# A change to a kernel

A Trainium2 kernel in Tile for eight cores. Each change is traced through the code before it is run; then its result is given, and at the end why.

## The inputs

From the reference program:

~~~python
kernel_name = 'mk_prb_d1_jaxref_r8_b5fa3d'
~~~

The reference program's inputs, by name, type and shape, before any split over the cores:

~~~text
L0_attn_x: bfloat16 [16, 256, 256]
L0_attn_gamma: bfloat16 [256]
L0_attn_beta: bfloat16 [256]
L0_attn_W1: bfloat16 [128, 256]
L0_attn_b1: bfloat16 [128]
L0_attn_W2: bfloat16 [64, 128]
L0_attn_b2: bfloat16 [64]
L0_attn_W3: bfloat16 [1, 64]
L0_attn_b3: bfloat16 [1]
L0_attn_Wqkv: bfloat16 [192, 256]
L0_attn_bqkv: bfloat16 [192]
L0_attn_Wout: bfloat16 [256, 64]
L0_attn_bout: bfloat16 [256]
L0_ffn_router: bfloat16 [256, 8]
L0_ffn_w_up_gate: bfloat16 [8, 256, 352]
L0_ffn_w_down: bfloat16 [8, 176, 256]
L0_ffn_shared_w_up_gate: bfloat16 [256, 1408]
L0_ffn_shared_w_down: bfloat16 [704, 256]
~~~

## The kernel

This version passes the check below.

~~~python
import concourse.bass as bass
from concourse import mybir
F32 = mybir.dt.float32
F16 = mybir.dt.float16
BF = mybir.dt.bfloat16
U16 = mybir.dt.uint16
ALU = mybir.AluOpType
AF = mybir.ActivationFunctionType
AX = mybir.AxisListType
EPS = 1e-5
CAP = 1280
NEG = -3.0e38
def input_shard_spec():
    return {"L0_attn_x": (("core_a", "core_b", "hbm"), None, None)}
def kernel(tc, ins, outs):
    nc = tc.nc
    V, S, G, T, Y = nc.vector, nc.scalar, nc.gpsimd, nc.tensor, nc.sync
    x = ins["L0_attn_x"]
    out = outs[0]
    groups = [list(range(8))]
    from contextlib import ExitStack
    es = ExitStack()
    C = es.enter_context(tc.sbuf_pool(name="const", bufs=1))
    W = es.enter_context(tc.sbuf_pool(name="work", bufs=2))
    PP = es.enter_context(tc.psum_pool(name="pp", bufs=2))
    PM = es.enter_context(tc.psum_pool(name="pm", bufs=3))
    PSM = es.enter_context(tc.psum_pool(name="psm", bufs=1))
    def col(name, n=128):
        return C.tile([n, 1], F32, name=name)
    xt = C.tile([128, 4, 256], BF, name="xt")
    xf = x[:, :, :].rearrange("b (h p) d -> p (b h) d", p=128)
    w1 = C.tile([128, 256], BF, name="w1")
    gb = C.tile([128, 2, 2], BF, name="gb")
    b1b = C.tile([128, 1], BF, name="b1b")
    b2b = C.tile([128, 1], BF, name="b2b")
    b3b = C.tile([128, 1], BF, name="b3b")
    w3b = C.tile([128, 1], BF, name="w3b")
    w2 = C.tile([64, 128], BF, name="w2")
    Y.dma_start(out=xt[:, 0, :], in_=xf[:, 0, :])
    S.dma_start(out=xt[:, 1, :], in_=xf[:, 1, :])
    Y.dma_start(out=w1[:], in_=ins["L0_attn_W1"][:, :])
    with nc.allow_non_contiguous_dma("tiny vectors"):
        S.dma_start(out=gb[:, 0, :], in_=ins["L0_attn_gamma"][:].rearrange("(a p) -> p a", p=128))
        Y.dma_start(out=b1b[:], in_=ins["L0_attn_b1"][:].unsqueeze(1))
        Y.dma_start(out=w2[:], in_=ins["L0_attn_W2"][:, :])
        S.dma_start(out=xt[:, 2:4, :], in_=xf[:, 2:4, :])
        for h in range(2):
            Y.dma_start(out=b2b[64 * h:64 * h + 64, :], in_=ins["L0_attn_b2"][:].unsqueeze(1))
        for h in range(2):
            Y.dma_start(out=w3b[64 * h:64 * h + 64, :], in_=ins["L0_attn_W3"][:, :].rearrange("a b -> b a"))
        Y.dma_start(out=b3b[:], in_=ins["L0_attn_b3"][:].partition_broadcast(128))
        Y.dma_start(out=gb[:, 1, :], in_=ins["L0_attn_beta"][:].rearrange("(a p) -> p a", p=128))
    rt = C.tile([128, 2, 8], BF, name="rt")
    Y.dma_start(out=rt[:], in_=ins["L0_ffn_router"][:, :].rearrange("(a p) e -> p a e", p=128))
    NF = 2112
    wg = C.tile([128, 2, NF], BF, name="wg")
    wu = C.tile([128, 2, NF], BF, name="wu")
    wd = C.tile([128, 17, 256], BF, name="wd")
    wug = ins["L0_ffn_w_up_gate"]
    sug = ins["L0_ffn_shared_w_up_gate"]
    for a in range(2):
        Y.dma_start(out=wg[:, a, 1408:NF], in_=sug[128 * a:128 * a + 128, 0:704])
        Y.dma_start(out=wu[:, a, 1408:NF], in_=sug[128 * a:128 * a + 128, 704:1408])
    wqkv = C.tile([64, 3, 256], BF, name="wqkv")
    Y.dma_start(out=wqkv[:], in_=ins["L0_attn_Wqkv"][:, :].rearrange("(t f) d -> f t d", f=64))
    bkv = C.tile([128, 3, 4], BF, name="bkv")
    with nc.allow_non_contiguous_dma("tiny vectors"):
        for g in range(8):
            Y.dma_start(
                out=bkv[16 * g:16 * g + 16, :, :],
                in_=ins["L0_attn_bqkv"][:].rearrange("(t s c) -> s t c", t=3, s=16))
    wo = C.tile([128, 2, 64], BF, name="wo")
    Y.dma_start(out=wo[:], in_=ins["L0_attn_Wout"][:, :].rearrange("(a p) k -> p a k", p=128))
    bo = C.tile([128, 256], BF, name="bo")
    Y.dma_start(out=bo[:], in_=ins["L0_attn_bout"][:].partition_broadcast(128))
    for a in range(2):
        Y.dma_start(out=wg[:, a, 0:1408].rearrange("p (e i) -> p e i", e=8),
                    in_=wug[:, 128 * a:128 * a + 128, 0:176].rearrange("e p i -> p e i"))
        Y.dma_start(out=wu[:, a, 0:1408].rearrange("p (e i) -> p e i", e=8),
                    in_=wug[:, 128 * a:128 * a + 128, 176:352].rearrange("e p i -> p e i"))
    Y.dma_start(out=wd[:, 0:11, :],
                in_=ins["L0_ffn_w_down"][:, :, :].rearrange("e i d -> (e i) d").rearrange("(t p) d -> p t d", p=128))
    Y.dma_start(out=wd[:, 11:16, :],
                in_=ins["L0_ffn_shared_w_down"][0:640, :].rearrange("(t p) d -> p t d", p=128))
    Y.dma_start(out=wd[0:64, 16, :], in_=ins["L0_ffn_shared_w_down"][640:704, :])
    PEe = mybir.EngineType.PE
    pe_order = ExitStack()
    pe_order.enter_context(tc.manual_schedule(engines={PEe}))
    act_order = ExitStack()
    act_order.enter_context(tc.manual_schedule(engines={mybir.EngineType.Activation}))
    setup = tc.manual_schedule(engines={mybir.EngineType.DVE, mybir.EngineType.Pool})
    setup.__enter__()
    ones = C.tile([128, 128], F32, name="ones")
    V.memset(ones[:], 1.0)
    wrm = C.tile([128, 512], BF, name="wrm")
    V.memset(wrm[:], 0.0)
    dum = C.tile([128, 1], F32, name="dum")
    S.activation(out=dum[:], in_=ones[:, 0:1], func=AF.Sqrt)
    idf = C.tile([128, 128], F32, name="idf")
    G.affine_select(out=idf[:], in_=ones[:], pattern=[[-1, 128]], compare_op=ALU.is_equal,
                    fill=0.0, base=0, channel_multiplier=1)
    idb = C.tile([128, 128], BF, name="idb")
    V.tensor_copy(out=idb[:], in_=idf[:])
    i2 = C.tile([128, 64], F16, name="i2")
    id16 = C.tile([128, 128], F16, name="id16")
    nid16 = C.tile([128, 128], F16, name="nid16")
    gmask = C.tile([128, 128], F16, name="gmask")
    ndiag = C.tile([128, 2, 256], F32, name="ndiag")
    one256 = W.tile([128, 256], F32, name="one256", tag="xh")
    onesb = C.tile([128, 128], BF, name="onesb")
    rtri = C.tile([128, 8, 8], F32, name="rtri")
    ltri = C.tile([128, 128], BF, name="ltri")
    wqz = C.tile([128, 2, 4, 240], F16, name="wqz")
    b3 = col("b3")
    V.tensor_copy(out=i2[0:64, :], in_=idf[0:64, 0:64])
    V.tensor_copy(out=i2[64:128, :], in_=idf[64:128, 64:128])
    V.tensor_copy(out=id16[:], in_=idf[:])
    V.tensor_scalar(out=nid16[:], in0=idf[:], scalar1=-1.0, scalar2=None, op0=ALU.mult)
    V.memset(one256[:], 1.0)
    V.memset(onesb[:], 1.0)
    gbf = C.tile([128, 2, 2], F32, name="gbf")
    for ih in range(2):
        G.affine_select(out=ndiag[:, ih, :], in_=one256[:], pattern=[[-1, 256]], compare_op=ALU.not_equal,
                        fill=0.0, base=128 * ih, channel_multiplier=1)
    gm1 = W.tile([128, 128], F32, name="gm1", tag="gm1", bufs=1)
    G.affine_select(out=gm1[:], in_=ones[:], pattern=[[-16, 8], [0, 16]], compare_op=ALU.is_ge,
                    fill=0.0, base=0, channel_multiplier=1)
    G.affine_select(out=gmask[:], in_=gm1[:], pattern=[[16, 8], [0, 16]], compare_op=ALU.is_ge,
                    fill=0.0, base=15, channel_multiplier=-1)
    G.affine_select(out=ltri[:], in_=ones[:], pattern=[[1, 128]], compare_op=ALU.is_gt,
                    fill=0.0, base=0, channel_multiplier=-1)
    G.affine_select(out=rtri[:].rearrange("p a b -> p (a b)"), in_=ones[:, 0:64], pattern=[[1, 8], [-1, 8]],
                    compare_op=ALU.is_gt, fill=0.0, base=0, channel_multiplier=0)
    G.tensor_copy(out=gbf[:, 0, :], in_=gb[:, 0, :])
    b1 = col("b1"); G.tensor_copy(out=b1[:], in_=b1b[:])
    G.memset(wqz[:], 0.0)
    b2 = col("b2"); G.tensor_copy(out=b2[:], in_=b2b[:])
    w3 = C.tile([128, 2], F16, name="w3")
    G.memset(w3[:], 0.0)
    G.tensor_copy(out=w3[0:64, 0:1], in_=w3b[0:64, :])
    pool_last = G.tensor_copy(out=w3[64:128, 1:2], in_=w3b[64:128, :])
    def warm(k):
        ps = PP.tile([128, 1024], F32, name="pwarm", tag="pp")
        for _ in range(k):
            T.matmul(out=ps[:, 0:512], lhsT=wrm[:, 0:128], rhs=wrm[:], start=True, stop=True)
    def mm(name, p=128, n=512, dt=F32):
        return PM.tile([p, n], dt, name=name, tag="mm")
    xht = C.tile([128, 2, 512], F32, name="xht")
    hneg = C.tile([128, 512], F32, name="hneg")
    hd = C.tile([128, 512, 2], F16, name="hd")
    u16 = C.tile([128, 512], F16, name="u16")
    c16 = C.tile([128, 512], F16, name="c16")
    mv = C.tile([128, 4, 2], F32, name="mv")
    rat = C.tile([128, 4], F32, name="rat")
    rp = C.tile([128, 2, 2, 2], F32, name="rp")
    sq = C.tile([128, 2, 2, 2], F32, name="sq")
    w1g = C.tile([128, 2, 128], F32, name="w1g")
    w2t = C.tile([128, 128], F16, name="w2t")
    w2n = C.tile([128, 64], F16, name="w2n")
    anchors = []
    def ln(b):
        st = W.tile([128, 2, 6], F32, name="st", tag="st")
        ve = W.tile([128, 2, 2], F32, name="ve", tag="ve")
        for v in range(2):
            u = 2 * b + v
            V.bn_stats(out=st[:, v, :], in_=xt[:, u, :])
            V.bn_aggr(out=mv[:, u, :], in_=st[:, v, :])
        m_ = mv[:, 2 * b:2 * b + 2, :]
        V.tensor_scalar(out=ve[:, :, 0:1], in0=m_[:, :, 1:2], scalar1=EPS, scalar2=None, op0=ALU.add)
        V.tensor_scalar(out=ve[:, :, 1:2], in0=m_[:, :, 1:2], scalar1=1.0 + EPS,
                        scalar2=EPS * EPS, op0=ALU.mult, op1=ALU.add)
        yield
        S.activation(out=sq[:, b], in_=ve[:], func=AF.Sqrt)
        V.reciprocal(out=rp[:, b], in_=sq[:, b])
        yield
        xh = W.tile([128, 2, 256], F32, name="xh", tag="xh")
        ps = mm(f"pxh{b}")
        for v in range(2):
            u = 2 * b + v
            V.tensor_scalar(out=xh[:, v, :], in0=xt[:, u, :], scalar1=mv[:, u, 0:1], scalar2=rp[:, b, v, 1:2],
                            op0=ALU.subtract, op1=ALU.mult)
            for a in range(2):
                T.transpose(out=ps[:, 256 * a + 128 * v:256 * a + 128 * v + 128],
                            in_=xh[:, v, 128 * a:128 * a + 128], identity=idf[:])
        yield
        bc = slice(256 * b, 256 * b + 256)
        V.tensor_copy(out=xht[:, 0, bc], in_=ps[:, 0:256])
        S.activation(out=xht[:, 1, bc], in_=ps[:, 256:512], func=AF.Copy)
        yield
        ps = mm(f"ph{b}", n=256)
        for a in range(2):
            T.matmul(out=ps[:], lhsT=w1g[:, a, :], rhs=xht[:, a, bc], start=(a == 0), stop=(a == 1))
        anchors.append(S.activation(out=u16[:, bc], in_=ps[:], func=AF.Identity, bias=b1[:], scale=1.0))
        anchors.append(V.tensor_scalar(out=hneg[:, bc], in0=ps[:], scalar1=-1.0, scalar2=None, op0=ALU.mult))
    def hid2(b):
        bc = slice(256 * b, 256 * b + 256)
        S.activation(out=hd[:, bc, :], in_=hneg[:, bc].unsqueeze(2).broadcast_to([128, 256, 2]), func=AF.Copy,
                     scale=-1.0)
        yield
        ps = mm(f"pc{b}", n=256)
        T.matmul(out=ps[:], lhsT=w2t[:], rhs=u16[:, bc], start=True, stop=True)
        S.activation(out=c16[:, bc], in_=ps[:], func=AF.Identity, bias=b2[:], scale=1.0)
    g0 = ln(0)
    next(g0)
    warm(5)
    next(g0)
    ps = mm("pw1", dt=BF, n=1024)
    for a in range(2):
        T.transpose(out=ps[:, 128 * a:128 * a + 128], in_=w1[:, 128 * a:128 * a + 128], identity=idb[:])
    for a in range(2):
        S.activation(out=w1g[:, a, :], in_=ps[:, 128 * a:128 * a + 128], func=AF.Copy, scale=gbf[:, 0, a:a + 1])
    warm(3)
    next(g0)
    warm(1)
    next(g0)
    for _ in g0:
        pass
    ps = mm("pw2", dt=BF, n=1024)
    T.transpose(out=ps[:, 0:64], in_=w2[:], identity=idb[0:64, 0:64])
    S.activation(out=w2t[:].rearrange("p (a f) -> p a f", a=2),
                 in_=ps[:, 0:64].unsqueeze(1).broadcast_to([128, 2, 64]), func=AF.Copy)
    S.activation(out=w2n[:], in_=ps[:, 0:64], func=AF.Copy, scale=-1.0)
    for _ in hid2(0):
        pass
    setup.__exit__(None, None, None)
    for a_ in (anchors[0], anchors[1], pool_last):
        es.enter_context(tc.issue_after(getattr(a_, "ins", a_)))
    def rows_ts(b, j0, pat):
        pt = W.tile([128, 8, 256], F16, name="pt", tag="pt", bufs=6)
        bc = slice(256 * b, 256 * b + 256)
        for rr, e in enumerate(pat):
            j = 256 * b + j0 + rr
            if e == "A":
                S.activation(out=pt[:, rr, :], in_=u16[:, bc], func=AF.Relu, bias=hneg[:, j:j + 1], scale=1.0)
            else:
                (G if e == "P" else V).tensor_scalar(out=pt[:, rr, :], in0=u16[:, bc], scalar1=hneg[:, j:j + 1],
                                                     scalar2=0.0, op0=ALU.add, op1=ALU.max)
        return pt
    def rows_s(c0, n, j0, nj):
        pt = W.tile([128, nj, n], F16, name="pts", tag="pts", bufs=4)
        G.tensor_tensor(out=pt[:], in0=u16[:, c0:c0 + n].unsqueeze(1).broadcast_to([128, nj, n]),
                        in1=hd[:, j0:j0 + nj, 0:1].broadcast_to([128, nj, n]), op=ALU.subtract)
        return pt
    def rows_s2(pt):
        V.tensor_scalar(out=pt[:], in0=pt[:], scalar1=0.0, scalar2=None, op0=ALU.max)
        return pt
    def rows_tt(c0, n, j0, nj):
        pt = W.tile([128, nj, n], F16, name="pt", tag="pt", bufs=6)
        V.tensor_tensor(
            out=pt[:].rearrange("p j (i c) -> p j i c", c=2),
            in0=u16[:, c0:c0 + n].rearrange("p (i c) -> p i c", c=2).unsqueeze(1).broadcast_to([128, nj, n // 2, 2]),
            in1=hd[:, j0:j0 + nj, :].unsqueeze(2).broadcast_to([128, nj, n // 2, 2]), op=ALU.min)
        return pt
    def layer2(pt, n, c0=None):
        m = 512 // n
        pp = PP.tile([128, 1024], F32, name="pp", tag="pp")
        ptv = pt[:].rearrange("p (s t) i -> p t s i", t=2)
        if c0 is not None:
            for bk in range(2):
                for t in range(2):
                    T.matmul(out=pp[64 * t:64 * t + 64, 512 * bk:512 * bk + 512], lhsT=i2[64 * bk:64 * bk + 64, :],
                             rhs=c16[64 * bk:64 * bk + 64, c0:c0 + n].unsqueeze(1).broadcast_to([64, m, n]),
                             start=True, stop=False)
        for bk in range(2):
            for t in range(2):
                T.matmul(out=pp[64 * t:64 * t + 64, 512 * bk:512 * bk + 512],
                         lhsT=w2t[:, 0:64] if c0 is None else w2n[:],
                         rhs=ptv[:, t, m * bk:m * bk + m, :], start=(c0 is None), stop=True)
        q = W.tile([128, 1024], F16, name="q", tag="q", bufs=5)
        if c0 is None:
            S.activation(out=q[:], in_=pp[:], func=AF.Relu, bias=b2[:], scale=1.0)
        else:
            S.activation(out=q[:], in_=pp[:], func=AF.Relu)
        return q
    def layer3(q, n, simp, j0, ih=0):
        for c in range(8):
            if n == 256:
                dst = simp[:, c % 2, j0 + 2 * (c // 2):j0 + 2 * (c // 2) + 2]
            else:
                dst = simp[:, ih, j0 + 2 * c:j0 + 2 * c + 2]
            T.matmul(out=dst, lhsT=q[:, 128 * c:128 * c + 128], rhs=w3[:], start=True, stop=True)
    base = C.tile([128, 4, 256], F32, name="base")
    xn0 = C.tile([128, 4, 256], BF, name="xn0")
    x0tb = C.tile([128, 2, 512], BF, name="x0tb")
    bcf = C.tile([128, 2, 4], F32, name="bcf")
    call = C.tile([128, 8, 8], F32, name="call")
    ee = C.tile([128, 4, 8], F32, name="ee")
    pos = C.tile([128, 4, 8], F32, name="pos")
    def x0():
        for u in range(4):
            V.tensor_scalar(out=xn0[:, u, :], in0=xt[:, u, :], scalar1=mv[:, u, 0:1],
                            scalar2=rp[:, u // 2, u % 2, 0:1], op0=ALU.subtract, op1=ALU.mult)
        rr = rp[:, :, :, 0:1].rearrange("p a b c -> p (a b c)")
        V.tensor_tensor(out=rat[:], in0=rr, in1=sq[:, :, :, 1:2].rearrange("p a b c -> p (a b c)"), op=ALU.mult)
        V.tensor_scalar(out=bcf[:, 0, :], in0=rr, scalar1=1.0, scalar2=None, op0=ALU.add)
        V.scalar_tensor_tensor(out=bcf[:, 1, :], in0=mv[:, :, 0], scalar=-1.0, in1=rr, op0=ALU.mult, op1=ALU.mult)
        V.tensor_copy(out=b3[:], in_=b3b[:])
        yield
        ps = mm("px0", dt=BF, n=1024)
        for a in range(2):
            for u in range(4):
                o = 512 * a + 128 * u
                T.transpose(out=ps[:, o:o + 128], in_=xn0[:, u, 128 * a:128 * a + 128], identity=idb[:])
        for a in range(2):
            S.activation(out=x0tb[:, a, :], in_=ps[:, 512 * a:512 * a + 512], func=AF.Copy)
    def base0():
        for u in range(4):
            G.tensor_scalar(out=base[:, u, :], in0=xt[:, u, :], scalar1=bcf[:, 0, u:u + 1],
                            scalar2=bcf[:, 1, u:u + 1], op0=ALU.mult, op1=ALU.add)
            yield
    cbp = C.tile([128, 11, 512], BF, name="cbp")
    cbd = nc.dram_tensor("cbd", [8, 512], BF)
    def router():
        rtf = C.tile([128, 2, 8], F32, name="rtf")
        V.tensor_copy(out=rtf[:], in_=rt[:])
        lg = C.tile([128, 4, 8], F32, name="lg")
        ps = mm("plg", p=8)
        for a in range(2):
            T.matmul(out=ps[:], lhsT=rtf[:, a, :], rhs=xht[:, a, :], start=(a == 0), stop=(a == 1))
        lgt = W.tile([8, 512], F32, name="lgt", tag="xh")
        S.activation(out=lgt[:], in_=ps[:], func=AF.Copy)
        yield
        ps = mm("plt", n=32)
        for u in range(4):
            T.transpose(out=ps[:, 8 * u:8 * u + 8], in_=lgt[:, 128 * u:128 * u + 128], identity=idf[0:8, 0:8])
        for u in range(4):
            V.tensor_scalar(out=lg[:, u, :], in0=ps[:, 8 * u:8 * u + 8], scalar1=rat[:, u:u + 1], scalar2=None,
                            op0=ALU.mult)
        top = C.tile([128, 4, 8], F32, name="top")
        rep = C.tile([128, 4, 8], F32, name="rep")
        for u in range(4):
            V.max(out=top[:, u, :], in_=lg[:, u, :])
        vfix = C.tile([128, 4, 8], F32, name="vfix")
        V.memset(vfix[:], NEG)
        V.tensor_copy(out=vfix[:, :, 0:2], in_=top[:, :, 0:2])
        for u in range(4):
            V.match_replace(out=rep[:, u, :], in_to_replace=vfix[:, u, :], in_values=lg[:, u, :], imm_value=NEG)
        sel01 = C.tile([128, 4, 8], F32, name="sel01")
        V.tensor_tensor(out=sel01[:], in0=rep[:], in1=lg[:], op=ALU.not_equal)
        selb = C.tile([128, 4, 8], BF, name="selb")
        V.tensor_copy(out=selb[:], in_=sel01[:])
        le = C.tile([128, 4, 8], F32, name="le")
        es_ = C.tile([128, 4], F32, name="es_")
        V.tensor_tensor(out=es_[:], in0=top[:, :, 0], in1=top[:, :, 1], op=ALU.add)
        V.scalar_tensor_tensor(out=le[:], in0=es_[:].unsqueeze(2).broadcast_to([128, 4, 8]), scalar=-0.5, in1=lg[:],
                               op0=ALU.mult, op1=ALU.add)
        yield
        S.activation(out=ee[:], in_=le[:], func=AF.Tanh)
        V.tensor_scalar(out=ee[:], in0=ee[:], scalar1=1.0, scalar2=0.5, op0=ALU.add, op1=ALU.mult)
        V.tensor_tensor(out=ee[:], in0=ee[:], in1=sel01[:], op=ALU.mult)
        yield
        ps = mm("ppos")
        for u in range(4):
            T.matmul(out=ps[:, 8 * u:8 * u + 8], lhsT=ltri[:], rhs=selb[:, u, :], start=True, stop=(u == 0))
            for k in range(u):
                T.matmul(out=ps[:, 8 * u:8 * u + 8], lhsT=onesb[:], rhs=selb[:, k, :], start=False, stop=(k == u - 1))
        for k in range(4):
            T.matmul(out=ps[:, 32:40], lhsT=onesb[:], rhs=selb[:, k, :], start=(k == 0), stop=(k == 3))
        V.tensor_copy(out=pos[:].rearrange("p u e -> p (u e)"), in_=ps[:, 0:32])
        cmine = C.tile([128, 8], F32, name="cmine")
        V.tensor_copy(out=cmine[:], in_=ps[:, 32:40])
        with tc.collective(replica_groups=groups, shared_outs=[call[:]], sems=1) as cc:
            (rs,) = cc.sems
            cc.remote_dma_broadcast_einops(call[:], cmine[:], remote_sem=rs, repeat="R p f -> S p R f")
            cc.wait_inc(rs, 16, acquire=[call[:]])
    def comb():
        pid = nc.vector.partition_id()
        cm = C.tile([128, 8, 8], F32, name="cm")
        V.tensor_tensor(out=cm[:], in0=call[:],
                        in1=rtri[:, bass.ds(pid, 1), :].rearrange("p a r -> p (a r)").unsqueeze(2).broadcast_to([128, 8, 8]),
                        op=ALU.mult)
        cb = C.tile([128, 8], F32, name="cb")
        V.tensor_reduce(out=cb[:], in_=cm[:].rearrange("p r e -> p e r"), axis=AX.X, op=ALU.add)
        V.tensor_tensor(out=pos[:], in0=pos[:], in1=cb[:].unsqueeze(1).broadcast_to([128, 4, 8]), op=ALU.add)
        V.scalar_tensor_tensor(out=ee[:], in0=pos[:], scalar=float(CAP), in1=ee[:], op0=ALU.is_lt, op1=ALU.mult)
        cbt = C.tile([8, 512], BF, name="cbt")
        yield
        yield
        ps = mm("pct", p=8)
        for u in range(4):
            T.transpose(out=ps[:, 128 * u:128 * u + 128], in_=ee[:, u, :], identity=idf[:])
        V.tensor_copy(out=cbt[:], in_=ps[:])
        yield
        Y.dma_start(out=cbd[:, :], in_=cbt[:])
        for e in range(8):
            lo = 176 * e
            while lo < 176 * e + 176:
                ft, p = lo // 128, lo % 128
                n = min(128 - p, 176 * e + 176 - lo)
                Y.dma_start(out=cbp[p:p + n, ft, :], in_=cbd[e, :].partition_broadcast(n))
                lo += n
    xnt16 = C.tile([128, 2, 512], F16, name="xnt16")
    bkvf = C.tile([128, 3, 4], F32, name="bkvf")
    wkr = C.tile([128, 2, 2, 4, 128], F16, name="wkr")
    kvt = C.tile([128, 2, 256, 8], F16, name="kvt")
    qq = C.tile([128, 4, 16, 4], F16, name="qq")
    wox = C.tile([128, 2, 4, 128], BF, name="wox")
    wor = C.tile([128, 4, 256], BF, name="wor")
    def tables_w():
        V.tensor_copy(out=gbf[:, 1, :], in_=gb[:, 1, :])
        V.tensor_copy(out=bkvf[:], in_=bkv[:])
        V.tensor_scalar(out=bkvf[:, 0, :], in0=bkvf[:, 0, :], scalar1=2.0 ** -0.5, scalar2=None, op0=ALU.mult)
        ps = mm("pwq", dt=BF, n=1024)
        for t in range(3):
            for a in range(2):
                o = (t * 2 + a) * 64
                T.transpose(out=ps[:, o:o + 64], in_=wqkv[:, t, 128 * a:128 * a + 128], identity=idb[0:64, 0:64])
        for a in range(2):
            V.tensor_scalar(out=wqz[:, a, :, 112:128], in0=ps[:, 64 * a:64 * a + 64].rearrange("p (s c) -> p c s", c=4),
                            scalar1=2.0 ** -0.5, scalar2=None, op0=ALU.mult)
            for t in range(2):
                o = (t * 2 + 2 + a) * 64
                S.activation(out=wkr[:, t, a].rearrange("p c (g s) -> p c g s", g=8),
                             in_=ps[:, o:o + 64].rearrange("p (s c) -> p c s", c=4).unsqueeze(2).broadcast_to([128, 4, 8, 16]),
                             func=AF.Copy)
            yield
    def xnt():
        for a in range(2):
            S.activation(out=xnt16[:, a, :], in_=xht[:, a, :], func=AF.Identity, bias=gbf[:, 1, a:a + 1],
                         scale=gbf[:, 0, a:a + 1])
            yield
    def tables_kv():
        for t in range(2):
            for cd in range(4):
                h2, d = cd // 2, cd % 2
                e = t * 4 + d * 2 + h2
                if cd % 2 == 0:
                    yield
                ps = mm(f"pkv{e}")
                for a in range(2):
                    T.matmul(out=ps[:], lhsT=wkr[:, t, a, cd, :], rhs=xnt16[:, a, :],
                             start=(a == 0), stop=(a == 1))
                S.activation(out=kvt[:, :, :, e].rearrange("p b j -> p (b j)"), in_=ps[:], func=AF.Identity,
                             bias=bkvf[:, 1 + t, cd:cd + 1], scale=1.0)
    def tables_q():
        ps = mm("pq")
        for cd in range(4):
            if cd % 2 == 0:
                yield
            for g in range(8):
                for a in range(2):
                    T.matmul(out=ps[:, 64 * cd:64 * cd + 64], lhsT=wqz[:, a, cd, 112 - 16 * g:240 - 16 * g],
                             rhs=xnt16[:, a, :].rearrange("p (u g r) -> p g u r", u=4, g=8)[:, g],
                             start=(g == 0 and a == 0), stop=(g == 7 and a == 1))
        yield
        for cd in range(4):
            e = (cd % 2) * 2 + cd // 2
            S.activation(out=qq[:, :, :, e], in_=ps[:, 64 * cd:64 * cd + 64].rearrange("p (u r) -> p u r", u=4),
                         func=AF.Identity, bias=bkvf[:, 0, cd:cd + 1], scale=1.0)
    def tables_x():
        for a in range(2):
            G.tensor_copy(out=wox[:, a].rearrange("p c (g s) -> p c g s", g=8),
                          in_=wo[:, a, :].rearrange("p (s c) -> p c s", c=4).unsqueeze(2).broadcast_to([128, 4, 8, 16]))
        yield
    def tables_o():
        for cd in range(4):
            if cd % 2 == 0:
                yield
            ps = mm(f"pwo{cd}", n=256)
            for a in range(2):
                T.matmul(out=ps[:, 128 * a:128 * a + 128], lhsT=wox[:, a, cd, :], rhs=idb[:],
                         start=True, stop=True)
            d, h2 = cd % 2, cd // 2
            S.activation(out=wor[:, d * 2 + h2, :], in_=ps[:, 0:256], func=AF.Copy)
    h2t = C.tile([128, 17, 512], BF, name="h2t")
    def ffn(ft, tail=False):
        n = 128 if ft < 16 else 64
        pg = mm("pg", p=n)
        pu = mm("pu", p=n)
        for ps_, w_ in ((pg, wg), (pu, wu)):
            for a in range(2):
                T.matmul(out=ps_[:], lhsT=w_[:, a, 128 * ft:128 * ft + n], rhs=x0tb[:, a, :],
                         start=(a == 0), stop=(a == 1))
        sg = W.tile([n, 512], BF, name="sg", tag="sg")
        S.activation(out=sg[:], in_=pg[:], func=AF.Silu)
        yield
        if ft < 11:
            hh = W.tile([n, 512], BF, name="hh", tag="hh")
            V.tensor_tensor(out=hh[:], in0=sg[:], in1=pu[:], op=ALU.mult)
            V.tensor_tensor(out=h2t[0:n, ft, :], in0=hh[:], in1=cbp[:, ft, :], op=ALU.mult)
        else:
            V.tensor_tensor(out=h2t[0:n, ft, :], in0=sg[:], in1=pu[:], op=ALU.mult)
    def ffn_down(u):
        ps = mm("pdn", n=256) if u < 1 else PP.tile([128, 1024], F32, name="pdn", tag="pp")
        for ft in range(17):
            n = 128 if ft < 16 else 64
            T.matmul(out=ps[:, 0:256], lhsT=h2t[0:n, ft, 128 * u:128 * u + 128], rhs=wd[0:n, ft, :],
                     start=(ft == 0), stop=False)
            if ft == 8:
                yield
        T.matmul(out=ps[:, 0:256], lhsT=onesb[0:1, :], rhs=bo[0:1, :], start=False, stop=True)
        finish(u, ps[:, 0:256])
    ot = C.tile([128, 4, 256], BF, name="ot")
    seen = set()
    seen_done = set()
    ov = out[:, :, :].rearrange("(r c) (h p) d -> p r (c h) d", c=2, p=128)
    def finish(u, ps):
        if u not in seen:
            seen.add(u)
            V.tensor_tensor(out=base[:, u, :], in0=base[:, u, :], in1=ps, op=ALU.add)
            return
        V.tensor_tensor(out=ot[:, u, :], in0=base[:, u, :], in1=ps, op=ALU.add)
        if u >= 2:
            lo = u
        elif seen_done.update([u]) is None and len(seen_done) == 2:
            lo, u = 0, 1
        else:
            return
        w = u + 1 - lo
        oa = W.tile([128, 8, w, 256], BF, name="oa", tag=("oa", "pts", "pt")[u - 1], bufs=(1, 4, 6)[u - 1])
        with tc.collective(replica_groups=groups, shared_outs=[oa[:]], sems=1) as cc:
            (rs,) = cc.sems
            cc.remote_dma_broadcast_einops(oa[:], ot[:, lo:u + 1, :], remote_sem=rs, repeat="R p c f -> S p R c f")
            cc.wait_inc(rs, 16, acquire=[oa[:]])
        for k in range(w):
            (Y if k % 2 else S).dma_start(out=ov[:, :, lo + k, :], in_=oa[:, :, k, :])
    def topk(u, simp):
        sims = [W.tile([128, 256], F32, name="sim0", tag="sim0")]
        for r in range(1, 4):
            sims.append(W.tile([128, 256], F32, name=f"sim{r}", tag=f"sim{r}", bufs=1) if u == 3 else sims[0])
        with tc.high_priority():
            V.scalar_tensor_tensor(out=sims[0][:], in0=simp[:, u % 2, :], scalar=b3[:], in1=ndiag[:, u % 2, :],
                                   op0=ALU.add, op1=ALU.mult)
        m8 = W.tile([128, 32], F32, name="m8", tag="m8")
        ix = W.tile([128, 32], U16, name="ix", tag="ix")
        ix4 = W.tile([128, 32], U16, name="ix4", tag="ix4")
        gt = W.tile([128, 400, 4], F32, name="gt", tag="gt")
        data = kvt[:, u // 2, :, :].bitcast(F32)
        for r in range(4):
            c = slice(8 * r, 8 * r + 8)
            V.max(out=m8[:, c], in_=sims[r][:])
            if u < 3:
                V.max_index(out=ix[:, c], in_max=m8[:, c], in_values=sims[r][:])
            if r < 3:
                V.match_replace(out=sims[r + 1][:], in_to_replace=m8[:, c], in_values=sims[r][:], imm_value=NEG)
            if u == 3:
                V.max_index(out=ix[:, c], in_max=m8[:, c], in_values=sims[r][:])
            if r == 1:
                V.tensor_scalar(out=ix4[:, 0:16], in0=ix[:, 0:16], scalar1=4.0, scalar2=None, op0=ALU.mult)
                G.indirect_copy(out=gt[:, 0:224, :], data=data, idxs=ix4[:, 0:14], i_know_this_is_slow=True)
        V.tensor_scalar(out=ix4[:, 16:26], in0=ix[:, 16:26], scalar1=4.0, scalar2=None, op0=ALU.mult)
        G.indirect_copy(out=gt[:, 224:400, :], data=data, idxs=ix4[:, 14:25], i_know_this_is_slow=True)
        return gt
    def attn(u, gt):
        gv = gt[:].bitcast(F16)
        t1 = W.tile([128, 25, 16, 4], F16, name="t1", tag="t1", bufs=1)
        g4 = gv.rearrange("p (t r) e -> p t r e", r=16)
        halves = ((0, 14), (14, 25))
        for lo, hi in halves:
            V.tensor_tensor(out=t1[:, lo:hi], in0=g4[:, lo:hi, :, 0:4],
                            in1=qq[:, u, :, :].unsqueeze(1).broadcast_to([128, hi - lo, 16, 4]), op=ALU.mult)
        t1v = t1[:].rearrange("p t r e -> p (t r) e")
        yield
        pss = []
        for lo, hi in halves:
            ps = mm("psc", n=448) if u < 3 else PP.tile([128, 1024], F32, name="psc", tag="pp")
            cols = slice(16 * lo, 16 * hi)
            n = 32 * (hi - lo)
            T.matmul(out=ps[:, 0:n], lhsT=id16[:], rhs=t1v[:, cols, 0:2], start=True, stop=False)
            T.matmul(out=ps[:, 0:n], lhsT=id16[:], rhs=t1v[:, cols, 2:4], start=False, stop=True)
            pss.append(ps)
        mx = W.tile([128, 3, 32], F16, name="mx", tag="mx")
        for h, (lo, hi) in enumerate(halves):
            V.tensor_reduce(out=mx[:, h, :], in_=pss[h][:, 0:32 * (hi - lo)].rearrange("p (t c) -> p c t", c=32),
                            axis=AX.X, op=ALU.max)
        V.tensor_tensor(out=mx[:, 2, :], in0=mx[:, 0, :], in1=mx[:, 1, :], op=ALU.max)
        t2 = W.tile([128, 400, 6], F16, name="t2", tag="t2", bufs=1)
        yield
        for h, (lo, hi) in enumerate(halves):
            n = 32 * (hi - lo)
            cols = slice(16 * lo, 16 * hi)
            T.matmul(out=pss[h][:, 0:n], lhsT=id16[:], rhs=t1v[:, cols, 0:2], start=True, stop=False)
            T.matmul(out=pss[h][:, 0:n], lhsT=id16[:], rhs=t1v[:, cols, 2:4], start=False, stop=False)
            T.matmul(out=pss[h][:, 0:n], lhsT=nid16[:], rhs=mx[:, 2:3, :].broadcast_to([128, hi - lo, 32]),
                     start=False, stop=True)
            S.activation(out=t2[:, 16 * lo:16 * hi, 4:6], in_=pss[h][:, 0:n].rearrange("p (n h) -> p n h", h=2),
                         func=AF.Exp)
            V.tensor_tensor(out=t2[:, 16 * lo:16 * hi, 0:4].rearrange("p n (d h) -> p n d h", d=2),
                            in0=gv[:, 16 * lo:16 * hi, 4:8].rearrange("p n (d h) -> p n d h", d=2),
                            in1=t2[:, 16 * lo:16 * hi, 4:6].unsqueeze(2).broadcast_to([128, 16 * (hi - lo), 2, 2]),
                            op=ALU.mult)
        yield
        tv = t2[:].rearrange("p (t r) e -> p t (r e)", r=16)
        pac = mm("pac", n=96)
        for k in range(25):
            T.matmul(out=pac[:], lhsT=id16[:], rhs=tv[:, k, :], start=(k == 0), stop=(k == 24))
        acc = pac[:].rearrange("p (r e) -> p r e", e=6)
        rl = W.tile([128, 16, 2], F32, name="rl", tag="rl")
        V.reciprocal(out=rl[:], in_=acc[:, :, 4:6])
        ao = W.tile([128, 4, 16], BF, name="ao", tag="ao")
        V.tensor_tensor(out=ao[:].rearrange("p (d h) r -> p r d h", d=2),
                        in0=acc[:, :, 0:4].rearrange("p r (d h) -> p r d h", d=2),
                        in1=rl[:].unsqueeze(2).broadcast_to([128, 16, 2, 2]), op=ALU.mult)
        ax = W.tile([128, 4, 8, 16], BF, name="ax", tag="ax")
        V.tensor_tensor(out=ax[:], in0=ao[:].unsqueeze(2).broadcast_to([128, 4, 8, 16]),
                        in1=gmask[:].rearrange("p (g r) -> p g r", r=16).unsqueeze(1).broadcast_to([128, 4, 8, 16]),
                        op=ALU.mult)
        yield
        ps = mm("pao", n=256)
        for cd in range(4):
            T.matmul(out=ps[:], lhsT=ax[:, cd].rearrange("p g r -> p (g r)"), rhs=wor[:, cd, :],
                     start=(cd == 0), stop=(cd == 3))
        finish(u, ps[:])
    bg = {}
    def at(n, f, *a):
        bg.setdefault(n, []).append((f, a))
    def ts(b, k, pat):
        return (lambda: rows_ts(b, 8 * k, pat), 256, None, b, 8 * k, 0)
    def sub(b, k):
        return (None, 256, None, b, 8 * k, 0)
    def sub16(u, j0):
        return (None, 128, None, u // 2, j0, u % 2)
    def tt(b, k):
        return (lambda: rows_tt(256 * b, 256, 256 * b + 8 * k, 8), 256, 256 * b, b, 8 * k, 0)
    def tt16(u, j0):
        return (lambda: rows_tt(128 * u, 128, 256 * (u // 2) + j0, 16), 128, 128 * u, u // 2, j0, u % 2)
    plan = [ts(0, 0, "DADDDADD"), tt(0, 1), tt(0, 2)]
    for k in range(3, 32):
        plan.append((tt(0, k), sub(0, k), ts(0, k, "DDADDDDD" if k < 12 else "DDDDDDDD"))[k % 3])
    for k in range(8):
        plan += [sub(1, 2 * k), ts(1, 2 * k + 1, "DADDADDD"),
                 (sub16 if k % 2 else tt16)(2, 128 + 16 * k)]
    for k in range(8):
        plan.append((sub16 if k in (1, 4) else tt16)(3, 128 + 16 * k))
    N = len(plan)
    U2 = N - 9
    at(1, ln, 1)
    at(5, tables_w)
    at(9, x0)
    at(11, hid2, 1)
    at(13, xnt)
    at(13, router)
    at(19, tables_kv)
    at(21, comb)
    at(31, tables_q)
    at(25, tables_x)
    at(37, tables_o)
    at(43, base0)
    for ft, n in zip([11, 12, 13, 14, 15, 16] + list(range(11)),
                     [15, 17, 19, 21, 25, 27, 29, 31, 33, 35, 37, 39, 41, 43, 45, 47, 49]):
        at(n, ffn, ft)
    at(53, lambda: at_attn(0))
    at(57, lambda: at_attn(1))
    at(51, ffn_down, 0)
    at(63, lambda: at_attn(2))
    gts = {}
    def tk(u, simp):
        with (tc.high_priority() if u > 2 else ExitStack()):
            gts[u] = topk(u, simp)
    def at_attn(u):
        yield from attn(u, gts[u])
    simps = {}
    def do_w3(n, q):
        _, nn, c0, b, j0, ih = plan[n]
        if b not in simps:
            simps[b] = PSM.tile([128, 2, 256], F32, name="simp", tag="simp")
        layer3(q, nn, simps[b], j0, ih)
        if n == 31:
            tk(0, simps[0])
            tk(1, simps[0])
        if n == U2:
            tk(2, simps[1])
    def step(gens, prio):
        left = []
        with tc.high_priority(offset=max(0, tc.cur_priority - prio)):
            for g in gens:
                try:
                    next(g)
                    left.append(g)
                except StopIteration:
                    pass
        return left
    live = []
    snap = []
    AHEAD, LATE = 4, 2
    subs = [n for n in range(N) if plan[n][0] is None]
    pts, raw, qs = {}, {}, {}
    def start_subs(k):
        while subs and (len(raw) < 4 or subs[0] <= k):
            n = subs.pop(0)
            _, nn, c0, b, j0, ih = plan[n]
            raw[n] = rows_s(256 * b + 128 * ih, nn, 256 * b + j0, 2048 // nn)
    for n in range(min(AHEAD, N)):
        if plan[n][0] is not None:
            pts[n] = plan[n][0]()
    start_subs(0)
    for n in range(N):
        snap.append(tc.cur_priority)
        if n == 30:
            act_order.close()
        m = n + AHEAD
        if m < N and plan[m][0] is not None:
            pts[m] = plan[m][0]()
        m = n + LATE
        if m in raw:
            with tc.high_priority(offset=max(0, tc.cur_priority - snap[max(0, m - AHEAD)]) if m < 32 else 0):
                pts[m] = rows_s2(raw.pop(m))
        qs[n] = layer2(pts.pop(n), plan[n][1], plan[n][2])
        start_subs(n)
        if n % 2:
            for m in (n - 3, n - 2):
                if m >= 0:
                    do_w3(m, qs.pop(m))
            live += [f(*a) for f, a in bg.get(n, [])]
            live = step(live, snap[max(0, n - 2)])
    do_w3(N - 2, qs.pop(N - 2))
    do_w3(N - 1, qs.pop(N - 1))
    tk(3, simps[1])
    a2, a3 = live[-1], at_attn(3)
    downs = [ffn_down(u) for u in range(1, 4)]
    def run(g):
        for _ in g:
            pass
    run(downs[0])
    for g in live[:-1]:
        run(g)
    next(a2)
    run(downs[1])
    next(a2)
    run(downs[2])
    next(a2)
    next(a3)
    next(a3)
    run(a2)
    next(a3)
    run(a3)
    pe_order.close()
    es.close()
~~~

## The check

Each version is built for the chip and then run in the instruction-level simulator with its race detector on. The run must end, and the outputs must be finite and agree with the reference within bounds. A version can fail by a data race, a semaphore race, a deadlock, NaN or inf, wrong values, a read of memory that it has not written, or a refusal by the build. The simulator fills memory that was never written with NaN and refuses most reads of bytes that still belong to an earlier tile. Tile gives a tile its slot at its first write; tiles of one tag take their slots in the order in which the code first writes them, while other ready work may be reordered; a deadlock over slots is found when the kernel is built.

## Change 1, to the kernel above

~~~diff
--- before.py
+++ after.py
@@ -553,7 +553,12 @@
         yield
         pss = []
         for lo, hi in halves:
-            ps = mm("psc", n=448) if u < 3 else PP.tile([128, 1024], F32, name="psc", tag="pp")
+            if u < 3:
+                ps = mm("psc", n=448)
+            else:
+                if lo == 0:
+                    both = PP.tile([128, 2, 512], F32, name="psc", tag="pp")
+                ps = both[:, min(lo, 1), :]
             cols = slice(16 * lo, 16 * hi)
             n = 32 * (hi - lo)
             T.matmul(out=ps[:, 0:n], lhsT=id16[:], rhs=t1v[:, cols, 0:2], start=True, stop=False)
@@ -717,10 +722,11 @@
     next(a2)
     run(downs[1])
     next(a2)
-    run(downs[2])
+    next(downs[2])
     next(a2)
     next(a3)
     next(a3)
+    run(downs[2])
     run(a2)
     next(a3)
     run(a3)
~~~

### Trace

1. Hunk by hunk.
- Hunk 1, in `attn`: for `u < 3` the scores stay in `mm("psc", n=448)` (tag "mm"). For `u == 3`, two tag-"pp" tiles of `[128, 1024]` become one `[128, 2, 512]` F32 tile named `both`, made when `lo == 0`; `ps` is `both[:, min(lo, 1), :]`.
- Hunk 2, the tail: `run(downs[2])` becomes `next(downs[2])` there, with `run(downs[2])` after the second `next(a3)`. This touches tag "pp", PE order and the place of `downs[2]`'s `finish` call.

2. Names and shapes of `both`. `halves = ((0, 14), (14, 25))`. First trip: lo = 0, `both` is bound, the index is min(0,1) = 0. Second and last trip: lo = 14, index 1, `both` still bound in the same generator frame. Each `ps` is a `[128, 512]` access pattern. Widths are n = 32*14 = 448 and 32*11 = 352, both under 512. The later uses, `pss[h][:, 0:n]` and its `.rearrange`, slice an access pattern, as `xf[:, 0, :]` does on a rearranged one. In bounds.

3. Banks. 2*512*4 = 4096 bytes, equal to the 1024*4 of the other "pp" tiles, so the slot size is unchanged: PP 2 slots * 2 banks, PM 3, PSM 1, eight in all. Half 0 covers bytes 0–2047, half 1 covers 2048–4095: one bank each, and no matmul straddles.

4. Does one half's `start=True` wipe the other's sums? The Trainium skill's PSUM page says a first matmul clears the bits of the whole 2 KiB bank on the quadrants it writes, and only that bank. Half 1's start touches its own bank. In the third stage each half opens again with `start=True`, adds one more matmul and closes with `nid16`; the halves stay apart. Values hold.

5. Can PE collide with a reader now that the halves share a tile? `V.tensor_reduce` reads half 0 while PE may write half 1: different banks. Within one bank, the PE rewrite follows the reduce as a tracked write after read, and `S.activation` Exp follows the closing matmul as a read after write. Tile generates these waits from the tile's accesses. Coarser tracking would only serialize, with no cycle: the Exp of half 0 needs nothing from half 1's third stage.

6. Generator positions. `ffn_down` yields once, at `ft == 8`, after nine matmuls. `next(downs[2])` therefore allocates u = 3's "pp" tile and writes ft 0–8; `run(downs[2])` does ft 9–16, the bias matmul and `finish(3)`. The open sum lies in its own bank. Between come a2's `pac` in PM and a3's scores in the other "pp" slot, so no foreign start reaches it.

7. Do the slots suffice? First writes of tag "pp" at the end run: downs[0], downs[1], downs[2], then `both`. With two slots, downs[2] takes the slot freed by downs[0]'s `finish(1)` add, and `both` the one freed by downs[1]'s `finish(2)` add. Both adds are traced earlier and need nothing later. With the old two score tiles, the second would have needed the slot of the still open downs[2] while PE order puts its remaining matmuls afterwards; the single tile removes that demand. Nothing allocates "pp" after `both`. No cycle.

8. PE program order, held by `manual_schedule`: downs[2] ft 0–8, a2 `pac` (25 matmuls), a3 scores (4), downs[2] ft 9–16 plus bias, a2 `pao`, a3's third stage. The second part of downs[2] needs `h2t`, whose `ffn` generators were run from `live[:-1]` before. a3's scores need `t1`, bufs=1, whose previous user a2 made its last read in its third stage, before `next(downs[2])`. Order closes.

9. `finish` order. downs[2]'s call for u = 3 is still first for that u, so it adds into `base`; a3's later call writes `ot` and broadcasts. `run(a2)` calling `finish(2)` remains after it. Collectives keep the sequence u = 2, then u = 3, the same on every core.

10. PM. a2's two `psc` tiles finish in its third stage, before `pac`; a3 uses none until its own `pac`. Unmoved.

11. Weighing: no fault emerged. The riskiest new access is a3's score write while downs[2] holds its tile open; `both = PP.tile([128, 2, 512], ...)` needs only one slot, which downs[1] has released. The forecast is a clean pass.

Verdict before the run: it passes the check (chance of passing: 93 in 100).

### Result

The version passed the check.

## Why change 1 passed

A near version deadlocked:

~~~text
concourse.bass_interp.DeadlockException: Deadlock detected!
Tile psc_2433 (needed by I-2434, InstMatmult from kernel.py::559) is waiting for a slot of tag 'pp' of pool 'pp' (bufs=2); all of that tag's slots are held by pdn_2385, psc_2430.
If the tiles on a line above must be live at the same time, raise bufs= for their tag or give some of them another tag.
Core 0, ins I-2435, InstMatmult from kernel.py::560 deadlocked waiting for instruction I-2434, InstMatmult from kernel.py::559 to start in instruction I-2435
Core 0, ins I-2438, InstTensorReduce from kernel.py::564 deadlocked waiting for instruction I-2435, InstMatmult from kernel.py::560 to complete in instruction I-2438
[cut]
~~~

From that version to this one:

~~~diff
--- before.py
+++ after.py
@@ -554,5 +554,10 @@
         pss = []
         for lo, hi in halves:
-            ps = mm("psc", n=448) if u < 3 else PP.tile([128, 1024], F32, name="psc", tag="pp")
+            if u < 3:
+                ps = mm("psc", n=448)
+            else:
+                if lo == 0:
+                    both = PP.tile([128, 2, 512], F32, name="psc", tag="pp")
+                ps = both[:, min(lo, 1), :]
             cols = slice(16 * lo, 16 * hi)
             n = 32 * (hi - lo)
~~~

The risk is the number of "pp" slots at the tail. `PP` has `bufs=2`. Change 1 splits `downs[2]`: `next(downs[2])` allocates its `pdn` tile and stops at `ft == 8`, and the remaining matmuls plus `finish` are traced only after `next(a3)` twice. While that tile is held, `attn(3)` needs its score space.

In the near version each half took its own "pp" tile, so three tiles were wanted at once. The message says so: `psc_2433` waits while `pdn_2385` and `psc_2430` hold both slots. `psc_2430` is still needed by a3's third stage, and `pdn_2385` (by the code, `downs[2]`'s tile) is released only after its later matmuls, which the PE `manual_schedule` keeps behind the blocked I-2434. That is the cycle.

The passing version makes one tile, `both = PP.tile([128, 2, 512], F32, name="psc", tag="pp")`, so demand is `pdn` plus `both`: two slots. Its size, 4096 bytes per partition, equals the other "pp" tiles. Each half is 2048 bytes, one bank, so one half's `start=True` clears only its own bank's bits, as the Trainium skill's PSUM page states. The slot rule comes from the message and the code.

The trace in hindsight. Step 7 decided it: it counted first writes of "pp", saw that two score tiles would need the slot of the open `downs[2]`, and that `both` removes that demand. The near run confirms that cycle exactly. Step 4 closed the other risk, two groups in one tile, by the bank-wide zero region; the pass agrees with it in the simulator, and a chip run is not run.

Recounted: widths 448 and 352, halves of 2048 bytes, 25 `pac` matmuls, four score matmuls, nine matmuls before the yield, banks 4 + 3 + 1 = 8. All hold. One reason in step 8 is false: the `ffn` generators were not run from `live[:-1]`. The last is started at n = 49 and, with its one `yield`, ends in the loop at n = 51; after the loop `live[:-1]` holds only `attn(1)`, and `run(downs[0])` already reads every `ft` of `h2t` before it is run. The conclusion that `h2t` is written before the second part of `downs[2]` stands.

The pass agrees with step 5 that no cycle closes over the shared tile; it does not show how finely Tile tracked the two halves.

To carry over. When an accumulation is left open across another routine's work on a manually ordered engine, count the tiles of its tag live at once against `bufs`, and when two groups are open at once in one tile, each with its own `start=True`, check that each has its own PSUM bank or its own quadrants.
